# A change to a kernel

A Trainium2 kernel in Tile for eight cores. Each change is traced through the code before it is run; then its result is given, and at the end why.

## The inputs

From the reference program:

~~~python
kernel_name = 'mk_macaron_d1_jaxref_r4_5462de'
~~~

The reference program's inputs, by name, type and shape, before any split over the cores:

~~~text
L0_attn_x: bfloat16 [2, 1024, 512]
L0_attn_Wu: bfloat16 [512, 512]
L0_attn_bu: bfloat16 [512]
L0_attn_Wv: bfloat16 [512, 512]
L0_attn_bv: bfloat16 [512]
L0_attn_Wg1: bfloat16 [128, 512]
L0_attn_bg1: bfloat16 [128]
L0_attn_Wg2: bfloat16 [512, 128]
L0_attn_bg2: bfloat16 [512]
L0_attn_conv_w: bfloat16 [512, 1, 3]
L0_attn_conv_b: bfloat16 [512]
L0_ffn_gate_weight: bfloat16 [8, 512]
L0_ffn_wi: bfloat16 [8, 512, 2048]
L0_ffn_wo: bfloat16 [8, 2048, 512]
~~~

## The kernel

This version passes the check below. Parts that the changes do not touch are left out, as marked.

~~~python
from contextlib import ExitStack
import ml_dtypes
import numpy as np
import concourse.bass as bass
import concourse.tile as tile
from concourse import mybir
DT = mybir.dt
F32, F16, BF16, I32 = DT.float32, DT.float16, DT.bfloat16, DT.int32
ALU = mybir.AluOpType
ACT = mybir.ActivationFunctionType
AX = mybir.AxisListType
ENG = mybir.EngineType
GROUPS = [list(range(8))]
ALL = ("core_a", "core_b", "hbm")
D = 512
CAP = 320
SLOTS = (128, 128, 64)
EPS = 1e-5
def input_shard_spec():
    return {
        "L0_ffn_wi": (ALL, None, None),
        "L0_ffn_wo": (ALL, None, None),
    }
def _const_f16():
    p = np.arange(128)
    neg = -(p[:, None] >= p[None, :]).astype(np.float32)
    iota = np.broadcast_to(p[None, :], (128, 128))
    return np.concatenate([np.eye(128), neg, np.ones((128, 128)), iota, np.full((128, 16), 1025.0)], 1).astype(np.float16)
def _const_f32():
    p = np.arange(128)
    c = np.arange(16)
    tok = c[None, :] * 128 + p[:, None] - 2048
    i3 = np.broadcast_to(np.array([1025, 1026, 1027])[None], (128, 3))
    i8 = np.broadcast_to(np.arange(8)[None] - 8, (128, 8))
    tk2 = np.stack([np.broadcast_to(128.0 * (c[None, :] - 16), (128, 16)), np.broadcast_to(p[:, None], (128, 16))], 2).reshape(128, 32)
    return np.concatenate([tok, i3, i8, np.zeros((128, 16)), tk2], 1).astype(np.float32)
def _const_core():
    out = np.zeros((8, 129), np.float32)
    for r in range(8):
        out[r, 0] = r - 8
        m = np.zeros((8, 12), np.float32)
        for q in range(8):
            if q // 4 != r // 4:
                continue
            m[q, 0:4] = q < r
            m[q, 4:8] = q == r + 1
            m[q, 8:12] = q == r - 1
        out[r, 1:97] = m.reshape(-1)
        cm = np.zeros((2, 16), np.float32)
        for i in range(2):
            cm[i, : 2 * r + i + 1] = 1
        out[r, 97:129] = cm.reshape(-1)
    return np.broadcast_to(out[:, None, :], (8, 128, 129)).copy()
def kernel(tc, ins, outs):
    with tc.manual_schedule(engines={ENG.PE, ENG.DVE, ENG.Activation, ENG.SP}):
        _kernel(tc, ins, outs)
def _kernel(tc, ins, outs):
    nc = tc.nc
    V, S, P, T = nc.vector, nc.scalar, nc.gpsimd, nc.tensor
# ... lines 60 to 65 left out
    def after(inst, prior, sync=False):
        cls = mybir.DependencyClass.Sync if sync else mybir.DependencyClass.NoSync
        tc.add_manual_dep(inst, prior.name, mybir.DependencyInfo(cls, mybir.DependencyReason.DATA), reason="order")
    with ExitStack() as es_:
        sb = es_.enter_context(tc.sbuf_pool(name="sb", bufs=1))
        dr = es_.enter_context(tc.tile_pool(name="dr", bufs=1, space=bass.MemoryType.DRAM))
        ph = es_.enter_context(tc.psum_pool(name="ph", bufs=3))
        po = es_.enter_context(tc.psum_pool(name="po", bufs=2))
        pt = es_.enter_context(tc.psum_pool(name="pt", bufs=2))
        pst = es_.enter_context(tc.psum_pool(name="ps", bufs=1))
        def t_(shape, dt, name):
            return sb.tile(shape, dt, name=name)
        def broadcast(name, pairs, early=300, outs=None):
            sends = []
            outs = outs or [o for o, _, _ in pairs]
            with ExitStack() as st:
                with tc.high_priority(offset=early):
                    cc = st.enter_context(tc.collective(replica_groups=GROUPS, shared_outs=outs, sems=1, stream=name))
                (r,) = cc.sems
                inc = 0
                for o, i, pat in pairs:
                    inc += cc.remote_dma_broadcast_einops(o, i, remote_sem=r, repeat=pat)
                    sends.append(list(nc.all_instructions())[-1])
                    if len(sends) > 1:
                        tc.declare_no_dep(sends[-1], sends[-2], reason="disjoint destinations")
                cc.wait_inc(r, inc, acquire=outs)
            return sends
        def load(eng, dst, src):
            return eng.dma_start(out=dst, in_=src)
        pid = nc.sync.partition_id()
        identb, gwr = t_([128, 128], BF16, "identb"), t_([8, D], BF16, "gwr")
        k16, k32, kc = t_([128, 528], F16, "k16"), t_([128, 75], F32, "k32"), t_([128, 129], F32, "kc")
        xo = t_([128, 2, D], BF16, "xo")
        wi, wo = t_([128, 4, 2048], BF16, "wi"), t_([128, 16, D], BF16, "wo")
        wur, wvr = t_([128, 4, D], BF16, "wur"), t_([128, 4, D], BF16, "wvr")
        wg1r, wg2r = t_([128, D], BF16, "wg1r"), t_([128, 4, 128], BF16, "wg2r")
# ... lines 102 to 109 left out
        def load_wi(g):
            return load(nc.sync, wi[:, :, 512 * g : 512 * g + 512], ins["L0_ffn_wi"][0, :, 512 * g : 512 * g + 512].rearrange("(k p) i -> p k i", p=128)).ins
        def load_wo(g):
            return load(nc.sync, wo[:, 4 * g : 4 * g + 4, :], ins["L0_ffn_wo"][0, 512 * g : 512 * g + 512, :].rearrange("(k p) d -> p k d", p=128)).ins
# ... lines 114 to 116 left out
        for row, nm, k in ((0, "bu", 4), (4, "bv", 4), (8, "bg1", 1), (9, "conv_b", 4)):
            load(nc.sync, vec[row : row + k, :], ins["L0_attn_" + nm][:].rearrange("(k p) -> k p", p=128))
        load(nc.sync, cw[:], ins["L0_attn_conv_w"][:, 0, :].rearrange("(k p) t -> p k t", p=128))
        load(nc.sync, cb[:], ins["L0_attn_conv_b"][:].unsqueeze(0))
        load(nc.sync, bg2[:], ins["L0_attn_bg2"][:].unsqueeze(0))
        load(nc.sync, wg1r[:], ins["L0_attn_Wg1"][:, :])
        load(nc.sync, wg2r[:], ins["L0_attn_Wg2"][:, :].rearrange("(k p) d -> p k d", p=128))
        identh, negl, onesh, iotah = (k16[:, 128 * i : 128 * i + 128] for i in range(4))
        c1025 = k16[:, 512:528]
        tokm, iota3, iota8, zer16 = k32[:, 0:16], k32[:, 16:19], k32[:, 19:27], k32[:, 27:43]
        tk2 = k32[:, 43:75].rearrange("p (c w) -> p c w", w=2)
        pidm8 = kc[:, 0:1]
        cmask = kc[:, 1:97].rearrange("p (q c) -> p q c", q=8)
        colmask = kc[:, 97:129].rearrange("p (i c) -> p i c", i=2)
        onesb = t_([128, 128], BF16, "onesb")
        V.memset(onesb[:], 1.0)
        ones1 = t_([1, 256], F16, "ones1")
        V.memset(ones1[:], 1.0)
        mhalf = t_([128, 2], F32, "mhalf")
# ... lines 136 to 141 left out
        xg = [t_([128, D], BF16, f"xg{j}") for j in range(3)]
        rg = [t_([128, D], F16, f"rg{j}") for j in range(3)]
        sg = [t_([128, 4], F32, f"sg{j}") for j in range(3)]
        for j in range(3):
            V.memset(xg[j][:], 0.0)
        def preload(func):
            S.activation(scr[:], one1[:], func)
        eb = dr.tile([3, 8, 128, D], F16, name="eb")
        nb = [dr.tile([8, 2, 128, D], F16, name="nb")][0]
        sd = dr.tile([8, 2, 128, 4], F32, name="sd")
        xb = dr.tile([8, 2, 128, D], BF16, name="xb")
        gwT = t_([128, 4, 8], BF16, "gwT")
        pg = pt.tile([128, 4, 8], BF16, name="pt_t")
# ... lines 155 to 157 left out
        pgs = pst.tile([128, 64], F32, name="ps_t")
# ... lines 159 to 163 left out
        V.tensor_tensor(glo[:], gwf[:], ghi[:], op=ALU.subtract)
        def stats(src, name):
            mv, st = t_([128, 2], F32, name + "mv"), t_([128, 6], F32, name + "st")
            rs = t_([128, 1], F32, name + "rs")
            V.bn_stats(st[:], src)
            V.bn_aggr(mv[:], st[:])
            V.tensor_scalar(rs[:], mv[:, 1:2], EPS, None, op0=ALU.add)
            pw = P.tensor_tensor(rs[:], rs[:], mhalf[:, 0:1], op=ALU.pow).ins
            return mv, rs, pw
        def gate(lg, name):
            mx, eq, e8 = t_([128, 2], F32, name + "mx"), t_([128, 2, 8], F32, name + "eq"), t_([128, 2], F32, name + "e8")
            V.tensor_reduce(mx[:], lg[:], axis=AX.X, op=ALU.max)
            for i in range(2):
                V.scalar_tensor_tensor(eq[:, i, :], lg[:, i, :], mx[:, i : i + 1], iota8, op0=ALU.is_equal, op1=ALU.mult)
            V.tensor_reduce(e8[:], eq[:], axis=AX.X, op=ALU.min)
            return mx, e8
        def top_prob(ll, mx, rs, name):
            nb_, ex, sm = t_([128, 2], F32, name + "nb"), t_([128, 2, 8], F32, name + "ex"), t_([128, 2], F32, name + "sm")
            for i in range(2):
                V.scalar_tensor_tensor(nb_[:, i : i + 1], mx[:, i : i + 1], -1.0, rs[i], op0=ALU.mult, op1=ALU.mult)
                S.activation(ex[:, i, :], ll[:, i, :], ACT.Exp, bias=nb_[:, i : i + 1], scale=rs[i], accum_out=sm[:, i : i + 1])
            return sm
        def half_inverse(sm, name):
            hp = t_([128, 2], F32, name)
            V.reciprocal(hp[:], sm[:])
            V.tensor_scalar(hp[:], hp[:], 0.5, None, op0=ALU.mult)
            return hp
        c16w = {}
        for w in (1, 6):
            c16w[w] = t_([128, 3, w], F16, f"c16w{w}")
            V.memset(c16w[w][:], 0.0)
            V.memset(c16w[w][:, :, 0:1], 16.0)
        oh = t_([128, 2, 128, 8], F16, "oh")
        ioT = t_([128, 128, 8], F16, "ioT")
        def route(eall, payload, w, dt, name):
            ea = eall[:].rearrange("p r i -> p (r i)")
            m, s = t_([128, 16], F16, name + "m"), t_([128, 16], F16, name + "s")
            pr = pst.tile([128, 64], F32, name="ps_t")
            T.matmul(pr[:, 0:16], onesh, c1025, start=True, stop=False)
            V.tensor_scalar(m[:], ea, pidm8, None, op0=ALU.is_equal)
            V.tensor_tensor_scan(s[:], m[:], zer16, 0.0, op0=ALU.add, op1=ALU.add)
            T.matmul(pr[:, 0:16], negl, m[:], start=False, stop=False)
            T.matmul(pr[:, 0:16], onesh, s[:], start=False, stop=True)
            pay = t_([128, 16, w], dt, name + "pay")
            payload(pay, m)
            hi, lo = t_([128, 16], F16, name + "hi"), t_([128, 16], F16, name + "lo")
            V.tensor_scalar(hi[:], pr[:, 0:16], 1.0 / 128, -127.0 / 256, op0=ALU.mult, op1=ALU.add)
            eq3, r3 = t_([128, 16, 3], dt, name + "eq3"), t_([128, 16, 3, w], dt, name + "r3")
            V.scalar_tensor_tensor(lo[:], hi[:], -128.0, pr[:, 0:16], op0=ALU.mult, op1=ALU.add)
            V.tensor_tensor(eq3[:], hi[:].unsqueeze(2).to_broadcast([128, 16, 3]), iota3.unsqueeze(1).to_broadcast([128, 16, 3]), op=ALU.is_equal)
            P.tensor_tensor(r3[:], eq3[:].unsqueeze(3).to_broadcast([128, 16, 3, w]), pay[:].unsqueeze(2).to_broadcast([128, 16, 3, w]), op=ALU.mult)
            pi = po.tile([128, 3, w], F32, name="po_t")
            T.matmul(pi[:].rearrange("p j w -> p (j w)"), onesh, c16w[w][:].rearrange("p j w -> p (j w)"), start=True, stop=False)
            for g in range(2):
                V.tensor_tensor(oh[:, g], ioT[:], lo[:, 8 * g : 8 * g + 8].unsqueeze(1).to_broadcast([128, 128, 8]), op=ALU.is_equal)
                for c in range(8):
                    T.matmul(pi[:].rearrange("p j w -> p (j w)"), oh[:, g, :, c], r3[:, 8 * g + c].rearrange("p j w -> p (j w)"), start=False, stop=g * 8 + c == 15)
            return pi
        def warm(n, pool=None):
            pool = pool or pst
            pw = pool.tile([128, D], F32, name=pool.name + "_t")
            for _ in range(n):
                T.matmul(pw[:], identh, k16[:, 0:512], start=True, stop=True)
        hT_all = [t_([128, 16, 128], F16, f"hT{j}") for j in range(3)]
        def ffn_all(src, name, finish, filler):
            nTs = {}
            def tr(j):
                n = SLOTS[j]
                ptt = pt.tile([128, 4, 128], F16, name="pt_t")
                for k in range(4):
                    T.transpose(ptt[:, k, 0:n], src[j][0:n, 128 * k : 128 * k + 128], identh[0:n, 0:n])
                nTs[j] = t_([128, 4, 128], F16, f"{name}nT{j}")
                V.tensor_copy(nTs[j][:, 0:2, 0:n], ptt[:, 0:2, 0:n])
                (S.copy if j == 0 else V.tensor_copy)(nTs[j][:, 2:4, 0:n], ptt[:, 2:4, 0:n])
            def up(j, gs):
                n = SLOTS[j]
                for g in gs:
                    pht = ph.tile([128, 4, 128], F32, name="ph_t")
                    for c in range(4):
                        ic = 4 * g + c
                        for k in range(4):
                            T.matmul(pht[:, c, 0:n], wi[:, k, 128 * ic : 128 * ic + 128], nTs[j][:, k, 0:n], start=k == 0, stop=k == 3)
                    S.activation(hT_all[j][:, 4 * g : 4 * g + 4, 0:n], pht[:, :, 0:n], ACT.Gelu)
            def down(j):
                n = SLOTS[j]
                pot = po.tile([128, D], F32, name="po_t")
                for ic in range(16):
                    T.matmul(pot[0:n, :], hT_all[j][:, ic, 0:n], wo[:, ic, :], start=ic == 0, stop=ic == 15)
                finish(j, n, pot)
            tr(0)
            filler()
            up(0, range(3))
            tr(1)
            up(0, [3])
            down(0)
            up(1, range(3))
            tr(2)
            up(1, [3])
            down(1)
            up(2, range(4))
            down(2)
        xT = t_([128, 4, 256], BF16, "xT")
        for i in range(2):
            ptx = pt.tile([128, 4, 128], BF16, name="pt_t")
# ... lines 268 to 276 left out
        plg = pst.tile([128, 2, 8], F32, name="ps_t")
# ... lines 278 to 282 left out
        eall0 = t_([128, 8, 2], F32, "eall0")
        broadcast("ea0", [(eall0[:], e0[:], "R p f -> S p R f")])
        sp0, sall0 = t_([128, 2, 4], BF16, "sp0"), t_([128, 8, 8], BF16, "sall0")
        V.tensor_copy(sp0[:, :, 0:2], ms0[:])
        sent0 = V.tensor_tensor(sp0[:, :, 2:4], ms0[:], sp0[:, :, 0:2], op=ALU.subtract).ins
        after(load_wi(1), sent0, sync=True)
# ... lines 289 to 294 left out
        for src, dst in ((wur, wuT),):
            for k in range(4):
                pw = pt.tile([128, 4, 128], BF16, name="pt_t")
# ... lines 298 to 302 left out
        sm0 = top_prob(lgs, mx0, [ms0[:, i, 1:2] for i in range(2)], "p0")
        Oo = t_([128, 2, 8], F16, "Oo")
        V.tensor_tensor(Oo[:], e0[:].unsqueeze(2).to_broadcast([128, 2, 8]), iota8.unsqueeze(1).to_broadcast([128, 2, 8]), op=ALU.is_equal)
        def pay0(pay, m):
            P.tensor_tensor(pay[:, :, 0:2], tk2, m[:].unsqueeze(2).to_broadcast([128, 16, 2]), op=ALU.mult)
            P.tensor_tensor(pay[:, :, 2:6], sall0[:].rearrange("p r (i w) -> p (r i) w", i=2), m[:].unsqueeze(2).to_broadcast([128, 16, 4]), op=ALU.mult)
        pi0 = route(eall0, pay0, 6, BF16, "r0")
        idx0 = t_([128, 3], I32, "idx0")
        with nc.allow_low_precision(reason="exact integers"):
            V.tensor_reduce(idx0[:], pi0[:, :, 0:2], axis=AX.X, op=ALU.add)
        ms3 = t_([128, 3, 2], F32, "ms3")
        preload(ACT.Gelu)
        V.tensor_reduce(ms3[:], pi0[:, :, 2:6].rearrange("p j (h w) -> p j w h", h=2), axis=AX.X, op=ALU.add)
        for j in range(3):
            n = SLOTS[j]
            P.indirect_dma_start(out=xg[j][0:n, :], out_offset=None, in_=x, in_offset=bass.IndirectOffsetOnAxis(ap=idx0[0:n, j : j + 1], axis=0), bounds_check=2047, oob_is_err=False)
        wg1T, wg2T = t_([128, 4, 128], BF16, "wg1T"), t_([128, 4, 128], BF16, "wg2T")
        bias = t_([128, 16], F32, "bias")
        pv = pt.tile([128, 16], BF16, name="pt_t")
        T.transpose(pv[:], vec[:], identb[0:16, 0:16])
        vecT = t_([128, 16], BF16, "vecT")
        S.copy(bias[:], pv[:])
        S.copy(vecT[:], pv[:])
        pm = po.tile([128, 5, 8], F32, name="po_t")
# ... lines 327 to 333 left out
        pw = pt.tile([128, 4, 128], BF16, name="pt_t")
# ... lines 335 to 337 left out
        pw = pt.tile([128, 4, 128], BF16, name="pt_t")
# ... lines 339 to 348 left out
        prk = pst.tile([128, 2, 8], F32, name="ps_t")
# ... lines 350 to 352 left out
        ng = [t_([128, D], F16, f"ng{j}") for j in range(3)]
        es = [t_([128, D], F16, f"es{j}") for j in range(3)]
        normed = []
        def norm_slots(j):
            n = SLOTS[j]
            normed.append(V.tensor_scalar(ng[j][0:n, :], xg[j][0:n, :], ms3[0:n, j, 0:1], ms3[0:n, j, 1:2], op0=ALU.subtract, op1=ALU.mult).ins)
        norm_slots(0)
        warm(4, ph)
        after(load_wo(0), normed[0], sync=True)
# ... lines 362 to 364 left out
        def own_slots():
            orr, ork, keep = t_([128, 2, 8], F32, "orr"), t_([128, 2], F32, "ork"), t_([128, 2], F32, "keep")
            V.tensor_tensor(orr[:], prk[:], Oo[:], op=ALU.mult)
            V.tensor_reduce(ork[:], orr[:], axis=AX.X, op=ALU.add)
            V.tensor_scalar(keep[:], ork[:], float(CAP), None, op0=ALU.is_lt)
            V.tensor_tensor(hp0[:], hp0[:], keep[:], op=ALU.mult)
            q1, q2 = t_([128, 2], F32, "q1"), t_([128, 2], F32, "q2")
            V.tensor_scalar(q1[:], ork[:], 128.0, 896.0, op0=ALU.is_ge, op1=ALU.mult)
            V.tensor_scalar(q2[:], ork[:], 256.0, 896.0, op0=ALU.is_ge, op1=ALU.mult)
            V.tensor_tensor(q1[:], q1[:], q2[:], op=ALU.add)
            V.tensor_tensor(q1[:], q1[:], ork[:], op=ALU.add)
            V.scalar_tensor_tensor(q2[:], e0[:], 128.0, q1[:], op0=ALU.mult, op1=ALU.add)
            V.scalar_tensor_tensor(q1[:], q2[:], 1024.0, keep[:], op0=ALU.add, op1=ALU.mult)
            ridx = t_([128, 2], I32, "ridx")
            V.tensor_copy(ridx[:], q1[:])
            return ridx
        identf = t_([128, 128], F32, "identf")
        cwf, dg = t_([128, 4, 3], F32, "cwf"), t_([128, 3, 4, 128], F16, "dg")
        tgh = t_([128, 3, 4, 8], F16, "tgh")
        got = {}
        def fin1(j, n, pot):
            V.tensor_copy(es[j][0:n, :], pot[0:n, :])
            broadcast(f"eb{j}", [(eb[j, :, 0:n, :], es[j][0:n, :], "R p f -> S R p f")])
        mgh = t_([128, 4, 8], F16, "mgh")
        cgh, cgl = t_([1, 2, 8], F16, "cgh"), t_([1, 2, 8], F16, "cgl")
        idx8, ss = t_([128, 8], I32, "idx8"), t_([128, 2, 4], F32, "ss")
        def fill1():
            norm_slots(1)
            norm_slots(2)
            V.memset(idx8[:], 2048)
            V.memset(ss[:], 0.0)
            V.tensor_copy(mgh[:], pm[:, 0:4, :])
            for i in range(2):
                V.tensor_copy(cgh[:, i, :], pm[0:1, 4, :])
                V.tensor_tensor(cgl[:, i, :], pm[0:1, 4, :], cgh[:, i, :], op=ALU.subtract)
            got["ridx"] = own_slots()
            V.tensor_copy(identf[:], identh)
            V.tensor_copy(cwf[:], cw[:])
            V.tensor_tensor(tgh[:], gwf[:].unsqueeze(1).to_broadcast([128, 3, 4, 8]), cwf[:].rearrange("p k a -> p a k").unsqueeze(3).to_broadcast([128, 3, 4, 8]), op=ALU.mult)
            for a in range(3):
                for k in range(4):
                    V.tensor_scalar(dg[:, a, k, :], identh, cwf[:, k, a : a + 1], None, op0=ALU.mult)
            for q in range(3):
                V.memset(rg[q][:], 0.0)
                V.memset(sg[q][:], 0.0)
        ffn_all(ng, "a", fin1, fill1)
        for src, dst in ((wvr, wvT),):
            for k in range(4):
                pw = pt.tile([128, 4, 128], BF16, name="pt_t")
                for r in range(4):
                    T.transpose(pw[:, r, :], src[:, r, 128 * k : 128 * k + 128], identb[:])
                S.copy(dst[:, k, :], pw[:].rearrange("p r c -> p (r c)"))
        preload(ACT.Sigmoid)
# ... lines 418 to 421 left out
        x1, x1p = t_([128, 2, D], F32, "x1"), [t_([128, 2, D], BF16, f"x1p{q}") for q in range(2)]
        x1T = [t_([128, 2, 4, 128], BF16, f"x1T{q}") for q in range(2)]
        n1, nT = t_([128, 2, D], F16, "n1"), t_([128, 4, 258], F16, "nT")
# ... lines 425 to 427 left out
        pot2 = [po.tile([128, D], F32, name="po_t") for i in range(2)]
        def x1_part(i, q, copy):
            T.matmul(pot2[i][:], identb[:], x1p[q][:, i, :], start=False, stop=False)
            ptf = ph.tile([128, 4, 128], BF16, name="ph_t")
            for k in range(4):
                T.transpose(ptf[:, k, :], x1p[q][:, i, 128 * k : 128 * k + 128], identb[:])
            return lambda: copy(x1T[q][:, i], ptf[:])
        def norm_part(i):
            ptn = pt.tile([128, 4, 128], F16, name="pt_t")
            for k in range(4):
                T.transpose(ptn[:, k, :], n1[:, i, 128 * k : 128 * k + 128], identh)
            S.copy(nT[:, :, 1 + 128 * i : 129 + 128 * i], ptn[:])
# ... lines 440 to 462 left out
        plg2 = pst.tile([128, 2, 8], F32, name="ps_t")
        def conv(i, a):
            for k in range(4):
                T.matmul(pot2[i][:, 128 * k : 128 * k + 128], nT[:, k, 128 * i + a : 128 * i + a + 128], dg[:, a, k, :], start=False, stop=False)
        def conv_gate(i, a):
            for k in range(4):
                T.matmul(plg2[:, i, :], nT[:, k, 128 * i + a : 128 * i + a + 128], tgh[:, a, k, :], start=False, stop=False)
        def proj(pht, w, c):
            for b in range(2):
                rc = 2 * c + b
                for k in range(4):
                    T.matmul(pht[:, b, :], w[:, k, 128 * rc : 128 * rc + 128], nTc[:, k, :], start=k == 0, stop=k == 3)
# ... lines 475 to 477 left out
        pht = ph.tile([128, 2, 256], F32, name="ph_t")
# ... lines 479 to 482 left out
        pu = [ph.tile([128, 2, 256], F32, name="ph_t")]
        proj(pu[0], wuT, 0)
        gt = t_([128, 4, 256], F32, "gt")
        for c in range(2):
            pgt = ph.tile([128, 2, 256], F32, name="ph_t")
# ... lines 488 to 493 left out
        pu.append(pt.tile([128, 2, 256], F32, name="pt_t"))
# ... lines 495 to 500 left out
        vb = t_([128, 4, 256], F32, "vb")
        for c in range(2):
            pht = pt.tile([128, 2, 256], F32, name="pt_t") if c == 0 else ph.tile([128, 2, 256], F32, name="ph_t")
# ... lines 504 to 538 left out
        for i in range(2):
            for rc in range(4):
                T.matmul(plg2[:, i, :], go[:, rc, 128 * i : 128 * i + 128], mgh[:, rc, :], start=False, stop=False)
        T.matmul(plg2f, ones1[:, 0:128], cgl[:].rearrange("p i e -> p (i e)"), start=False, stop=True)
        for rc in range(4):
            T.matmul(pot2[1][:], go[:, rc, 128:256], wuT[:, rc, :], start=False, stop=rc == 3)
        rsnd = t_([128, 2, D], F16, "rsnd")
        x2b = t_([128, 2, D], BF16, "x2b")
        ln2 = [stats(pot2[0][:], "s20")]
        mx2, e2 = gate(plg2, "g2")
        eall2 = t_([128, 8, 2], F32, "eall2")
        broadcast("ea2", [(eall2[:], e2[:], "R p f -> S p R f")])
        def rows(i):
            mv2, rs2, _ = ln2[i]
            V.tensor_scalar(rsnd[:, i, :], pot2[i][:], mv2[:, 0:1], rs2[:, 0:1], op0=ALU.subtract, op1=ALU.mult)
            S.copy(x2b[:, i, :], pot2[i][:])
        def nb_pairs():
            rows(0)
            yield nb[:, 0], rsnd[:, 0, :], "R p f -> S R p f"
            ln2.append(stats(pot2[1][:], "s21"))
            rows(1)
            yield nb[:, 1], rsnd[:, 1, :], "R p f -> S R p f"
        nb_sends = broadcast("nb", nb_pairs(), outs=[nb[:]])
        lg2 = t_([128, 2, 8], F32, "lg2")
        V.tensor_copy(lg2[:], plg2[:])
        sm2 = top_prob(lg2, mx2, [ln2[i][1][:, 0:1] for i in range(2)], "p2")
        preload(ACT.Gelu)
        def pay2(pay, m):
            P.tensor_tensor(pay[:, :, 0], tokm, m[:], op=ALU.mult)
        pi2 = route(eall2, pay2, 1, F16, "r2")
        idx2 = t_([128, 3], I32, "idx2")
        V.tensor_copy(idx2[:], pi2[:, :, 0])
        V.tensor_copy(idx8[:, 0:3], idx2[:])
        hp2 = half_inverse(sm2, "hp2")
        V.tensor_copy(ss[:, :, 0], hp2[:])
        for i in range(2):
            V.reciprocal(ss[:, i, 1:2], ln2[i][1][:])
            V.tensor_copy(ss[:, i, 2:3], ln2[i][0][:, 0:1])
        warm(19)
        def pull(dst, src, j):
            n = SLOTS[j]
            return P.indirect_dma_start(out=dst[j][0:n, :], out_offset=None, in_=src, in_offset=bass.IndirectOffsetOnAxis(ap=idx2[0:n, j : j + 1], axis=0), bounds_check=2047, oob_is_err=False).ins
        nbf = nb[:].rearrange("r i p f -> (r i p) f")
        ib = t_([128, 8, 8], I32, "ib")
        xs = [t_([128, 8, D], BF16, f"xs{i}") for i in range(2)]
        sends = []
        for i in range(2):
            half = D // 2 if i == 0 else D
            sends += broadcast(f"xb{i}", [(xs[i][:, :, c : c + half], x2b[:, i, c : c + half], "R p f -> S p R f") for c in range(0, D, half)], outs=[xs[i][:]])
            nc.sync.dma_start(out=out.rearrange("(r i p) d -> p i r d", i=2, p=128)[:, i], in_=xs[i][:])
        after(sends[0], nb_sends[1])
        g0 = pull(rg, nbf, 0)
        after(g0, sends[0])
        g1 = pull(rg, nbf, 1)
        g2 = pull(rg, nbf, 2)
        snds = broadcast("sd", [
            (sd[:].rearrange("r i p f -> r p i f"), ss[:], "R p i f -> S R p i f"),
            (ib[:], idx8[:].rearrange_multi_partition("(q p) f -> q p f", p=16), "R q p f -> S (R p) q f"),
        ])
        after(snds[0], g2)
        after(sends[1], snds[1])
        after(sends[1], g1, sync=True)
        after(sends[2], sends[1])
        sdf = sd[:].rearrange("r i p f -> (r i p) f")
        for j in range(3):
            after(pull(sg, sdf, j), sends[2])
        fs = [t_([128, D], BF16, f"fs{j}") for j in range(3)]
        y = [t_([128, D], F32, f"y{j}") for j in range(3)]
        fr = [t_([128, SLOTS[j] // 16, D], BF16, f"fr{j}") for j in range(3)]
        trig, scat = [], []
        def fin3(j, n, pot):
            V.tensor_scalar(y[j][0:n, :], rg[j][0:n, :], sg[j][0:n, 1:2], sg[j][0:n, 2:3], op0=ALU.mult, op1=ALU.add)
            V.scalar_tensor_tensor(fs[j][0:n, :], pot[0:n, :], sg[j][0:n, 0:1], y[j][0:n, :], op0=ALU.mult, op1=ALU.add)
            trig.append(broadcast(f"fr{j}", [(fr[j][:], fs[j][0:n, :].rearrange_multi_partition("(q p) f -> q p f", p=16), "R q p f -> S (R p) q f")])[0])
            group = []
            for q in range(n // 16):
                sc = P.indirect_dma_start(out=out, out_offset=bass.IndirectOffsetOnAxis(ap=ib[:, q, j : j + 1], axis=0), in_=fr[j][:, q, :], in_offset=None, bounds_check=2047, oob_is_err=False).ins
                tc.declare_no_dep(sc, group="scatter", reason="slots hold distinct tokens")
                tc.add_to_no_dep_group("scatter", sc)
                group.append(sc)
            scat.append(group)
        ffn_all(rg, "c", fin3, lambda: None)
        for j, k in ((1, 4), (2, 3)):
            after(trig[j], scat[j - 1][k - 1])
            after(scat[j - 1][k], trig[j])
~~~

## The check

Each version is built for the chip and then run in the instruction-level simulator with its race detector on. The run must end, and the outputs must be finite and agree with the reference within bounds. A version can fail by a data race, a semaphore race, a deadlock, NaN or inf, wrong values, a read of memory that it has not written, or a refusal by the build. The simulator fills memory that was never written with NaN and refuses most reads of bytes that still belong to an earlier tile. Tile gives a tile its slot at its first write; tiles of one tag take their slots in the order in which the code first writes them, while other ready work may be reordered; a deadlock over slots is found when the kernel is built.

## Change 1, to the kernel above

~~~diff
--- before.py
+++ after.py
@@ -24,16 +24,14 @@
 def _const_f16():
     p = np.arange(128)
     neg = -(p[:, None] >= p[None, :]).astype(np.float32)
-    iota = np.broadcast_to(p[None, :], (128, 128))
-    return np.concatenate([np.eye(128), neg, np.ones((128, 128)), iota, np.full((128, 16), 1025.0)], 1).astype(np.float16)
+    iota = np.broadcast_to(p[None, :] + 1, (128, 128))
+    return np.concatenate([np.eye(128), neg, np.ones((128, 128)), iota], 1).astype(np.float16)
 def _const_f32():
     p = np.arange(128)
     c = np.arange(16)
-    tok = c[None, :] * 128 + p[:, None] - 2048
-    i3 = np.broadcast_to(np.array([1025, 1026, 1027])[None], (128, 3))
     i8 = np.broadcast_to(np.arange(8)[None] - 8, (128, 8))
     tk2 = np.stack([np.broadcast_to(128.0 * (c[None, :] - 16), (128, 16)), np.broadcast_to(p[:, None], (128, 16))], 2).reshape(128, 32)
-    return np.concatenate([tok, i3, i8, np.zeros((128, 16)), tk2], 1).astype(np.float32)
+    return np.concatenate([i8, np.zeros((128, 16)), tk2], 1).astype(np.float32)
 def _const_core():
     out = np.zeros((8, 129), np.float32)
     for r in range(8):
@@ -94,7 +92,7 @@
             return eng.dma_start(out=dst, in_=src)
         pid = nc.sync.partition_id()
         identb, gwr = t_([128, 128], BF16, "identb"), t_([8, D], BF16, "gwr")
-        k16, k32, kc = t_([128, 528], F16, "k16"), t_([128, 75], F32, "k32"), t_([128, 129], F32, "kc")
+        k16, k32, kc = t_([128, 512], F16, "k16"), t_([128, 56], F32, "k32"), t_([128, 129], F32, "kc")
         xo = t_([128, 2, D], BF16, "xo")
         wi, wo = t_([128, 4, 2048], BF16, "wi"), t_([128, 16, D], BF16, "wo")
         wur, wvr = t_([128, 4, D], BF16, "wur"), t_([128, 4, D], BF16, "wvr")
@@ -122,9 +120,8 @@
         load(nc.sync, wg1r[:], ins["L0_attn_Wg1"][:, :])
         load(nc.sync, wg2r[:], ins["L0_attn_Wg2"][:, :].rearrange("(k p) d -> p k d", p=128))
         identh, negl, onesh, iotah = (k16[:, 128 * i : 128 * i + 128] for i in range(4))
-        c1025 = k16[:, 512:528]
-        tokm, iota3, iota8, zer16 = k32[:, 0:16], k32[:, 16:19], k32[:, 19:27], k32[:, 27:43]
-        tk2 = k32[:, 43:75].rearrange("p (c w) -> p c w", w=2)
+        iota8, zer16 = k32[:, 0:8], k32[:, 8:24]
+        tk2 = k32[:, 24:56].rearrange("p (c w) -> p c w", w=2)
         pidm8 = kc[:, 0:1]
         cmask = kc[:, 1:97].rearrange("p (q c) -> p q c", q=8)
         colmask = kc[:, 97:129].rearrange("p (i c) -> p i c", i=2)
@@ -140,7 +137,7 @@
         V.memset(one1[:], 1.0)
         scr = t_([128, 1], F32, "scr")
         xg = [t_([128, D], BF16, f"xg{j}") for j in range(3)]
-        rg = [t_([128, D], F16, f"rg{j}") for j in range(3)]
+        rg = [None] + [t_([128, D], F16, f"rg{j}") for j in (1, 2)]
         sg = [t_([128, 4], F32, f"sg{j}") for j in range(3)]
         for j in range(3):
             V.memset(xg[j][:], 0.0)
@@ -149,7 +146,6 @@
         eb = dr.tile([3, 8, 128, D], F16, name="eb")
         nb = [dr.tile([8, 2, 128, D], F16, name="nb")][0]
         sd = dr.tile([8, 2, 128, 4], F32, name="sd")
-        xb = dr.tile([8, 2, 128, D], BF16, name="xb")
         gwT = t_([128, 4, 8], BF16, "gwT")
         pg = pt.tile([128, 4, 8], BF16, name="pt_t")
         for k in range(4):
@@ -189,79 +185,64 @@
             V.tensor_scalar(hp[:], hp[:], 0.5, None, op0=ALU.mult)
             return hp
         c16w = {}
-        for w in (1, 6):
-            c16w[w] = t_([128, 3, w], F16, f"c16w{w}")
+        for w in (2, 6):
+            c16w[w] = t_([128, w], F16, f"c16w{w}")
             V.memset(c16w[w][:], 0.0)
-            V.memset(c16w[w][:, :, 0:1], 16.0)
-        oh = t_([128, 2, 128, 8], F16, "oh")
+            V.memset(c16w[w][:, 0:1], 16.0)
+        oh = [t_([128, 2, n, 8], F16, f"oh{j}") for j, n in enumerate(SLOTS)]
         ioT = t_([128, 128, 8], F16, "ioT")
-        def route(eall, payload, w, dt, name):
+        def ranks(eall, name):
             ea = eall[:].rearrange("p r i -> p (r i)")
             m, s = t_([128, 16], F16, name + "m"), t_([128, 16], F16, name + "s")
+            rk = t_([128, 3, 8, 2], F16, name + "rk")
             pr = pst.tile([128, 64], F32, name="ps_t")
-            T.matmul(pr[:, 0:16], onesh, c1025, start=True, stop=False)
             V.tensor_scalar(m[:], ea, pidm8, None, op0=ALU.is_equal)
             V.tensor_tensor_scan(s[:], m[:], zer16, 0.0, op0=ALU.add, op1=ALU.add)
-            T.matmul(pr[:, 0:16], negl, m[:], start=False, stop=False)
+            T.matmul(pr[:, 0:16], negl, m[:], start=True, stop=False)
             T.matmul(pr[:, 0:16], onesh, s[:], start=False, stop=True)
-            pay = t_([128, 16, w], dt, name + "pay")
-            payload(pay, m)
-            hi, lo = t_([128, 16], F16, name + "hi"), t_([128, 16], F16, name + "lo")
-            V.tensor_scalar(hi[:], pr[:, 0:16], 1.0 / 128, -127.0 / 256, op0=ALU.mult, op1=ALU.add)
-            eq3, r3 = t_([128, 16, 3], dt, name + "eq3"), t_([128, 16, 3, w], dt, name + "r3")
-            V.scalar_tensor_tensor(lo[:], hi[:], -128.0, pr[:, 0:16], op0=ALU.mult, op1=ALU.add)
-            V.tensor_tensor(eq3[:], hi[:].unsqueeze(2).to_broadcast([128, 16, 3]), iota3.unsqueeze(1).to_broadcast([128, 16, 3]), op=ALU.is_equal)
-            P.tensor_tensor(r3[:], eq3[:].unsqueeze(3).to_broadcast([128, 16, 3, w]), pay[:].unsqueeze(2).to_broadcast([128, 16, 3, w]), op=ALU.mult)
-            pi = po.tile([128, 3, w], F32, name="po_t")
-            T.matmul(pi[:].rearrange("p j w -> p (j w)"), onesh, c16w[w][:].rearrange("p j w -> p (j w)"), start=True, stop=False)
-            for g in range(2):
-                V.tensor_tensor(oh[:, g], ioT[:], lo[:, 8 * g : 8 * g + 8].unsqueeze(1).to_broadcast([128, 128, 8]), op=ALU.is_equal)
-                for c in range(8):
-                    T.matmul(pi[:].rearrange("p j w -> p (j w)"), oh[:, g, :, c], r3[:, 8 * g + c].rearrange("p j w -> p (j w)"), start=False, stop=g * 8 + c == 15)
+            V.scalar_tensor_tensor(rk[:, 0].rearrange("p r i -> p (r i)"), pr[:, 0:16], 1.0, m[:], op0=ALU.add, op1=ALU.mult)
+            return rk
+        def one_hot(rk, j, i):
+            n = SLOTS[j]
+            if j and i == 0:
+                V.tensor_scalar(rk[:, j], rk[:, 0], -128.0 * j, None, op0=ALU.add)
+            V.tensor_tensor(oh[j][:, i], ioT[:, 0:n], rk[:, j, :, i].unsqueeze(1).to_broadcast([128, n, 8]), op=ALU.is_equal)
+        def slot_sums(j, pay, w, halves=(0, 1), pi=None):
+            n = SLOTS[j]
+            if pi is None:
+                pi = po.tile([128, w], F32, name="po_t")
+                T.matmul(pi[0:n, :], onesh[:, 0:n], c16w[w][:], start=True, stop=False)
+            for i in halves:
+                for r in range(8):
+                    T.matmul(pi[0:n, :], oh[j][:, i, :, r], pay[:, 2 * r + i, :], start=False, stop=i == 1 and r == 7)
             return pi
         def warm(n, pool=None):
             pool = pool or pst
             pw = pool.tile([128, D], F32, name=pool.name + "_t")
             for _ in range(n):
                 T.matmul(pw[:], identh, k16[:, 0:512], start=True, stop=True)
-        hT_all = [t_([128, 16, 128], F16, f"hT{j}") for j in range(3)]
-        def ffn_all(src, name, finish, filler):
-            nTs = {}
-            def tr(j):
-                n = SLOTS[j]
-                ptt = pt.tile([128, 4, 128], F16, name="pt_t")
-                for k in range(4):
-                    T.transpose(ptt[:, k, 0:n], src[j][0:n, 128 * k : 128 * k + 128], identh[0:n, 0:n])
-                nTs[j] = t_([128, 4, 128], F16, f"{name}nT{j}")
-                V.tensor_copy(nTs[j][:, 0:2, 0:n], ptt[:, 0:2, 0:n])
-                (S.copy if j == 0 else V.tensor_copy)(nTs[j][:, 2:4, 0:n], ptt[:, 2:4, 0:n])
-            def up(j, gs):
-                n = SLOTS[j]
-                for g in gs:
-                    pht = ph.tile([128, 4, 128], F32, name="ph_t")
-                    for c in range(4):
-                        ic = 4 * g + c
-                        for k in range(4):
-                            T.matmul(pht[:, c, 0:n], wi[:, k, 128 * ic : 128 * ic + 128], nTs[j][:, k, 0:n], start=k == 0, stop=k == 3)
-                    S.activation(hT_all[j][:, 4 * g : 4 * g + 4, 0:n], pht[:, :, 0:n], ACT.Gelu)
-            def down(j):
-                n = SLOTS[j]
-                pot = po.tile([128, D], F32, name="po_t")
-                for ic in range(16):
-                    T.matmul(pot[0:n, :], hT_all[j][:, ic, 0:n], wo[:, ic, :], start=ic == 0, stop=ic == 15)
-                finish(j, n, pot)
-            tr(0)
-            filler()
-            up(0, range(3))
-            tr(1)
-            up(0, [3])
-            down(0)
-            up(1, range(3))
-            tr(2)
-            up(1, [3])
-            down(1)
-            up(2, range(4))
-            down(2)
+        def rows_T(src, nT, lo, n, split=False):
+            ptt = pt.tile([128, 4, 128], F16, name="pt_t")
+            for k in range(4):
+                T.transpose(ptt[:, k, 0:n], src[0:n, 128 * k : 128 * k + 128], identh[0:n, 0:n])
+            V.tensor_copy(nT[:, 0:2, lo : lo + n], ptt[:, 0:2, 0:n])
+            (S.copy if split else V.tensor_copy)(nT[:, 2:4, lo : lo + n], ptt[:, 2:4, 0:n])
+        def up(nT, hT, n, gs):
+            cpb = 4 if n <= 128 else 2
+            for g in gs:
+                pht = ph.tile([128, cpb, 512 // cpb], F32, name="ph_t")
+                for c in range(cpb):
+                    ic = cpb * g + c
+                    for k in range(4):
+                        T.matmul(pht[:, c, 0:n], wi[:, k, 128 * ic : 128 * ic + 128], nT[:, k, 0:n], start=k == 0, stop=k == 3)
+                S.activation(hT[:, cpb * g : cpb * g + cpb, 0:n], pht[:, :, 0:n], ACT.Gelu)
+        def down(hT, lo, n):
+            pot = po.tile([128, D], F32, name="po_t")
+            for ic in range(16):
+                T.matmul(pot[0:n, :], hT[:, ic, lo : lo + n], wo[:, ic, :], start=ic == 0, stop=ic == 15)
+            return pot
+        nT0, nT12 = t_([128, 4, 128], F16, "nT0"), t_([128, 4, 192], F16, "nT12")
+        hT0, hT12 = t_([128, 16, 128], F16, "hT0"), t_([128, 16, 192], F16, "hT12")
         xT = t_([128, 4, 256], BF16, "xT")
         for i in range(2):
             ptx = pt.tile([128, 4, 128], BF16, name="pt_t")
@@ -303,19 +284,40 @@
         sm0 = top_prob(lgs, mx0, [ms0[:, i, 1:2] for i in range(2)], "p0")
         Oo = t_([128, 2, 8], F16, "Oo")
         V.tensor_tensor(Oo[:], e0[:].unsqueeze(2).to_broadcast([128, 2, 8]), iota8.unsqueeze(1).to_broadcast([128, 2, 8]), op=ALU.is_equal)
-        def pay0(pay, m):
-            P.tensor_tensor(pay[:, :, 0:2], tk2, m[:].unsqueeze(2).to_broadcast([128, 16, 2]), op=ALU.mult)
-            P.tensor_tensor(pay[:, :, 2:6], sall0[:].rearrange("p r (i w) -> p (r i) w", i=2), m[:].unsqueeze(2).to_broadcast([128, 16, 4]), op=ALU.mult)
-        pi0 = route(eall0, pay0, 6, BF16, "r0")
-        idx0 = t_([128, 3], I32, "idx0")
-        with nc.allow_low_precision(reason="exact integers"):
-            V.tensor_reduce(idx0[:], pi0[:, :, 0:2], axis=AX.X, op=ALU.add)
-        ms3 = t_([128, 3, 2], F32, "ms3")
+        pay0, tkb = t_([128, 16, 6], BF16, "pay0"), t_([128, 16, 2], BF16, "tkb")
+        P.tensor_copy(tkb[:], tk2)
+        P.tensor_copy(pay0[:, :, 0:2], tk2)
+        P.tensor_copy(pay0[:, :, 2:6], sall0[:].rearrange("p r (i w) -> p (r i) w", i=2))
+        idx0, ms3 = t_([128, 3], I32, "idx0"), t_([128, 3, 2], F32, "ms3")
+        def slot_index(dst, pi, n):
+            with nc.allow_low_precision(reason="exact integers"):
+                V.tensor_reduce(dst, pi[0:n, 0:2], axis=AX.X, op=ALU.add)
+        def slot_stats(j, pi):
+            n = SLOTS[j]
+            V.tensor_reduce(ms3[0:n, j, :], pi[0:n, 2:6].rearrange("p (h w) -> p w h", h=2), axis=AX.X, op=ALU.add)
+        def pull0(j):
+            n = SLOTS[j]
+            P.indirect_dma_start(out=xg[j][0:n, :], out_offset=None, in_=x, in_offset=bass.IndirectOffsetOnAxis(ap=idx0[0:n, j : j + 1], axis=0), bounds_check=2047, oob_is_err=False)
+        rk0 = ranks(eall0, "r0")
+        one_hot(rk0, 0, 0)
+        one_hot(rk0, 0, 1)
+        pi0 = slot_sums(0, pay0, 6)
+        one_hot(rk0, 2, 0)
+        slot_index(idx0[:, 0:1], pi0, 128)
+        pull0(0)
+        one_hot(rk0, 1, 0)
+        one_hot(rk0, 1, 1)
+        pi1 = slot_sums(1, pay0, 6)
+        slot_stats(0, pi0)
         preload(ACT.Gelu)
-        V.tensor_reduce(ms3[:], pi0[:, :, 2:6].rearrange("p j (h w) -> p j w h", h=2), axis=AX.X, op=ALU.add)
-        for j in range(3):
-            n = SLOTS[j]
-            P.indirect_dma_start(out=xg[j][0:n, :], out_offset=None, in_=x, in_offset=bass.IndirectOffsetOnAxis(ap=idx0[0:n, j : j + 1], axis=0), bounds_check=2047, oob_is_err=False)
+        one_hot(rk0, 2, 1)
+        slot_index(idx0[:, 1:2], pi1, 128)
+        pull0(1)
+        pi2 = slot_sums(2, pay0, 6)
+        slot_stats(1, pi1)
+        slot_index(idx0[0:64, 2:3], pi2, 64)
+        pull0(2)
+        slot_stats(2, pi2)
         wg1T, wg2T = t_([128, 4, 128], BF16, "wg1T"), t_([128, 4, 128], BF16, "wg2T")
         bias = t_([128, 16], F32, "bias")
         pv = pt.tile([128, 16], BF16, name="pt_t")
@@ -378,7 +380,6 @@
             ridx = t_([128, 2], I32, "ridx")
             V.tensor_copy(ridx[:], q1[:])
             return ridx
-        identf = t_([128, 128], F32, "identf")
         cwf, dg = t_([128, 4, 3], F32, "cwf"), t_([128, 3, 4, 128], F16, "dg")
         tgh = t_([128, 3, 4, 8], F16, "tgh")
         got = {}
@@ -387,27 +388,35 @@
             broadcast(f"eb{j}", [(eb[j, :, 0:n, :], es[j][0:n, :], "R p f -> S R p f")])
         mgh = t_([128, 4, 8], F16, "mgh")
         cgh, cgl = t_([1, 2, 8], F16, "cgh"), t_([1, 2, 8], F16, "cgl")
-        idx8, ss = t_([128, 8], I32, "idx8"), t_([128, 2, 4], F32, "ss")
+        ss = t_([128, 2, 4], F32, "ss")
         def fill1():
             norm_slots(1)
             norm_slots(2)
-            V.memset(idx8[:], 2048)
             V.memset(ss[:], 0.0)
             V.tensor_copy(mgh[:], pm[:, 0:4, :])
             for i in range(2):
                 V.tensor_copy(cgh[:, i, :], pm[0:1, 4, :])
                 V.tensor_tensor(cgl[:, i, :], pm[0:1, 4, :], cgh[:, i, :], op=ALU.subtract)
             got["ridx"] = own_slots()
-            V.tensor_copy(identf[:], identh)
             V.tensor_copy(cwf[:], cw[:])
             V.tensor_tensor(tgh[:], gwf[:].unsqueeze(1).to_broadcast([128, 3, 4, 8]), cwf[:].rearrange("p k a -> p a k").unsqueeze(3).to_broadcast([128, 3, 4, 8]), op=ALU.mult)
             for a in range(3):
                 for k in range(4):
                     V.tensor_scalar(dg[:, a, k, :], identh, cwf[:, k, a : a + 1], None, op0=ALU.mult)
             for q in range(3):
-                V.memset(rg[q][:], 0.0)
+                if q:
+                    V.memset(rg[q][:], 0.0)
                 V.memset(sg[q][:], 0.0)
-        ffn_all(ng, "a", fin1, fill1)
+        rows_T(ng[0], nT0, 0, 128, split=True)
+        fill1()
+        up(nT0, hT0, 128, range(4))
+        rows_T(ng[1], nT12, 0, 128)
+        rows_T(ng[2], nT12, 128, 64)
+        up(nT12, hT12, 192, [0])
+        fin1(0, 128, down(hT0, 0, 128))
+        up(nT12, hT12, 192, range(1, 8))
+        fin1(1, 128, down(hT12, 0, 128))
+        fin1(2, 64, down(hT12, 128, 64))
         for src, dst in ((wvr, wvT),):
             for k in range(4):
                 pw = pt.tile([128, 4, 128], BF16, name="pt_t")
@@ -543,81 +552,132 @@
         for rc in range(4):
             T.matmul(pot2[1][:], go[:, rc, 128:256], wuT[:, rc, :], start=False, stop=rc == 3)
         rsnd = t_([128, 2, D], F16, "rsnd")
-        x2b = t_([128, 2, D], BF16, "x2b")
         ln2 = [stats(pot2[0][:], "s20")]
         mx2, e2 = gate(plg2, "g2")
         eall2 = t_([128, 8, 2], F32, "eall2")
         broadcast("ea2", [(eall2[:], e2[:], "R p f -> S p R f")])
+        nbs = [t_([128, 8, D], F16, f"nbs{i}") for i in range(2)]
         def rows(i):
             mv2, rs2, _ = ln2[i]
             V.tensor_scalar(rsnd[:, i, :], pot2[i][:], mv2[:, 0:1], rs2[:, 0:1], op0=ALU.subtract, op1=ALU.mult)
-            S.copy(x2b[:, i, :], pot2[i][:])
-        def nb_pairs():
-            rows(0)
-            yield nb[:, 0], rsnd[:, 0, :], "R p f -> S R p f"
-            ln2.append(stats(pot2[1][:], "s21"))
-            rows(1)
-            yield nb[:, 1], rsnd[:, 1, :], "R p f -> S R p f"
-        nb_sends = broadcast("nb", nb_pairs(), outs=[nb[:]])
+        rows(0)
+        sends = broadcast("nb0", [(nbs[0][:], rsnd[:, 0, :], "R p f -> S p R f")])
+        ln2.append(stats(pot2[1][:], "s21"))
+        rows(1)
+        for c in (0, 256):
+            sends += broadcast(f"nb1{c}", [(nbs[1][:, :, c : c + 256], rsnd[:, 1, c : c + 256], "R p f -> S p R f")])
+        rk2 = ranks(eall2, "r2")
+        one_hot(rk2, 0, 0)
+        one_hot(rk2, 0, 1)
         lg2 = t_([128, 2, 8], F32, "lg2")
         V.tensor_copy(lg2[:], plg2[:])
         sm2 = top_prob(lg2, mx2, [ln2[i][1][:, 0:1] for i in range(2)], "p2")
         preload(ACT.Gelu)
-        def pay2(pay, m):
-            P.tensor_tensor(pay[:, :, 0], tokm, m[:], op=ALU.mult)
-        pi2 = route(eall2, pay2, 1, F16, "r2")
-        idx2 = t_([128, 3], I32, "idx2")
-        V.tensor_copy(idx2[:], pi2[:, :, 0])
-        V.tensor_copy(idx8[:, 0:3], idx2[:])
+        one_hot(rk2, 2, 0)
+        one_hot(rk2, 2, 1)
         hp2 = half_inverse(sm2, "hp2")
         V.tensor_copy(ss[:, :, 0], hp2[:])
         for i in range(2):
             V.reciprocal(ss[:, i, 1:2], ln2[i][1][:])
             V.tensor_copy(ss[:, i, 2:3], ln2[i][0][:, 0:1])
-        warm(19)
+        one_hot(rk2, 1, 0)
+        one_hot(rk2, 1, 1)
+        nbd = broadcast("nbd", [(nb[:, i], rsnd[:, i, :], "R p f -> S R p f") for i in range(2)], outs=[nb[:]])
+        sst = t_([128, 8, 2, 4], F32, "sst")
+        sds = broadcast("sd", [
+            (sst[:].rearrange("p r i f -> p r (i f)"), ss[:].rearrange("p i f -> p (i f)"), "R p f -> S p R f"),
+            (sd[:].rearrange("r i p f -> r p i f"), ss[:], "R p i f -> S R p i f"),
+        ], outs=[sst[:], sd[:]])
+        after(nbd[0], sends[2])
+        after(sds[0], nbd[0])
+        after(nbd[1], sds[1])
+        psel = [ph.tile([128, 2, 128], F32, name="ph_t") for _ in range(2)]
+        zer1 = t_([1, 128], F16, "zer1")
+        P.memset(zer1[:], 0.0)
+        for q in range(2):
+            T.matmul(psel[q][:].rearrange("p k n -> p (k n)"), zer1[:], ones1[:], start=True, stop=False)
+        def select(i, q):
+            for r in range(8):
+                for k in range(2):
+                    T.matmul(psel[q][:, k, :], nbs[i][:, r, 256 * q + 128 * k : 256 * q + 128 * k + 128], oh[0][:, i, :, r], start=False, stop=i == 1 and r == 7 and k == 1)
+        select(0, 0)
+        select(0, 1)
+        pi2 = [slot_sums(0, tkb, 2), None, slot_sums(2, tkb, 2)]
+        warm(4)
+        select(1, 0)
+        V.tensor_copy(nT0[:, 0:2, :], psel[0][:])
+        select(1, 1)
+        S.copy(nT0[:, 2:4, :], psel[1][:])
+        idx2 = t_([128, 3], I32, "idx2")
+        slot_index(idx2[:, 0:1], pi2[0], 128)
+        slot_index(idx2[0:64, 2:3], pi2[2], 64)
         def pull(dst, src, j):
             n = SLOTS[j]
             return P.indirect_dma_start(out=dst[j][0:n, :], out_offset=None, in_=src, in_offset=bass.IndirectOffsetOnAxis(ap=idx2[0:n, j : j + 1], axis=0), bounds_check=2047, oob_is_err=False).ins
         nbf = nb[:].rearrange("r i p f -> (r i p) f")
-        ib = t_([128, 8, 8], I32, "ib")
+        sdf = sd[:].rearrange("r i p f -> (r i p) f")
         xs = [t_([128, 8, D], BF16, f"xs{i}") for i in range(2)]
-        sends = []
-        for i in range(2):
-            half = D // 2 if i == 0 else D
-            sends += broadcast(f"xb{i}", [(xs[i][:, :, c : c + half], x2b[:, i, c : c + half], "R p f -> S p R f") for c in range(0, D, half)], outs=[xs[i][:]])
-            nc.sync.dma_start(out=out.rearrange("(r i p) d -> p i r d", i=2, p=128)[:, i], in_=xs[i][:])
-        after(sends[0], nb_sends[1])
-        g0 = pull(rg, nbf, 0)
-        after(g0, sends[0])
-        g1 = pull(rg, nbf, 1)
-        g2 = pull(rg, nbf, 2)
-        snds = broadcast("sd", [
-            (sd[:].rearrange("r i p f -> r p i f"), ss[:], "R p i f -> S R p i f"),
-            (ib[:], idx8[:].rearrange_multi_partition("(q p) f -> q p f", p=16), "R q p f -> S (R p) q f"),
-        ])
-        after(snds[0], g2)
-        after(sends[1], snds[1])
-        after(sends[1], g1, sync=True)
-        after(sends[2], sends[1])
-        sdf = sd[:].rearrange("r i p f -> (r i p) f")
-        for j in range(3):
-            after(pull(sg, sdf, j), sends[2])
-        fs = [t_([128, D], BF16, f"fs{j}") for j in range(3)]
-        y = [t_([128, D], F32, f"y{j}") for j in range(3)]
-        fr = [t_([128, SLOTS[j] // 16, D], BF16, f"fr{j}") for j in range(3)]
+        outv = out.rearrange("(r i p) d -> p i r d", i=2, p=128)
+        def base(i, r):
+            if r % 4 == 3:
+                S.activation(xs[i][:, r, :], nbs[i][:, r, :], ACT.Identity, bias=sst[:, r, i, 2:3], scale=sst[:, r, i, 1:2])
+                nc.sync.dma_start(out=outv[:, i, r - 3 : r + 1], in_=xs[i][:, r - 3 : r + 1, :])
+            else:
+                V.tensor_scalar(xs[i][:, r, :], nbs[i][:, r, :], sst[:, r, i, 1:2], sst[:, r, i, 2:3], op0=ALU.mult, op1=ALU.add)
+        fs = [t_([128, D + 2], BF16, f"fs{j}") for j in range(3)]
+        y = [x1[:, 0, :], x1[:, 1, :], vb[:, 0:2, :].rearrange("p k n -> p (k n)")]
         trig, scat = [], []
-        def fin3(j, n, pot):
-            V.tensor_scalar(y[j][0:n, :], rg[j][0:n, :], sg[j][0:n, 1:2], sg[j][0:n, 2:3], op0=ALU.mult, op1=ALU.add)
-            V.scalar_tensor_tensor(fs[j][0:n, :], pot[0:n, :], sg[j][0:n, 0:1], y[j][0:n, :], op0=ALU.mult, op1=ALU.add)
-            trig.append(broadcast(f"fr{j}", [(fr[j][:], fs[j][0:n, :].rearrange_multi_partition("(q p) f -> q p f", p=16), "R q p f -> S (R p) q f")])[0])
+        def fin3(j, pot, cuts):
+            n = SLOTS[j]
+            V.scalar_tensor_tensor(fs[j][0:n, 0:D], pot[0:n, :], sg[j][0:n, 0:1], y[j][0:n], op0=ALU.mult, op1=ALU.add)
             group = []
-            for q in range(n // 16):
-                sc = P.indirect_dma_start(out=out, out_offset=bass.IndirectOffsetOnAxis(ap=ib[:, q, j : j + 1], axis=0), in_=fr[j][:, q, :], in_offset=None, bounds_check=2047, oob_is_err=False).ins
-                tc.declare_no_dep(sc, group="scatter", reason="slots hold distinct tokens")
-                tc.add_to_no_dep_group("scatter", sc)
-                group.append(sc)
+            for lo, hi in cuts:
+                fr = t_([128, (hi - lo) // 16, D + 2], BF16, f"fr{j}{lo}")
+                trig.append(broadcast(f"fr{j}{lo}", [(fr[:], fs[j][lo:hi, :].rearrange_multi_partition("(q p) f -> q p f", p=16), "R q p f -> S (R p) q f")])[0])
+                for q in range((hi - lo) // 16):
+                    sc = P.indirect_dma_start(out=out, out_offset=bass.IndirectOffsetOnAxis(ap=fr[:, q, D : D + 2].bitcast(I32), axis=0), in_=fr[:, q, 0:D], in_offset=None, bounds_check=2047, oob_is_err=False).ins
+                    tc.declare_no_dep(sc, group="scatter", reason="slots hold distinct tokens")
+                    tc.add_to_no_dep_group("scatter", sc)
+                    group.append(sc)
             scat.append(group)
-        ffn_all(rg, "c", fin3, lambda: None)
-        for j, k in ((1, 4), (2, 3)):
-            after(trig[j], scat[j - 1][k - 1])
-            after(scat[j - 1][k], trig[j])
+        def keep_index(j):
+            n = SLOTS[j]
+            V.tensor_copy(fs[j][0:n, D : D + 2].bitcast(I32), idx2[0:n, j : j + 1])
+        def base_rows(j, src):
+            n = SLOTS[j]
+            V.tensor_scalar(y[j][0:n], src, sg[j][0:n, 1:2], sg[j][0:n, 2:3], op0=ALU.mult, op1=ALU.add)
+        up(nT0, hT0, 128, [0])
+        pi2[1] = slot_sums(1, tkb, 2)
+        slot_index(idx2[:, 1:2], pi2[1], 128)
+        keep_index(0)
+        for i in range(2):
+            for r in range(4):
+                base(i, r)
+        pull(sg, sdf, 0)
+        up(nT0, hT0, 128, [1])
+        up(nT0, hT0, 128, [2])
+        for i in range(2):
+            for r in range(4, 8):
+                base(i, r)
+        up(nT0, hT0, 128, [3])
+        for j in (1, 2):
+            pull(rg, nbf, j)
+            pull(sg, sdf, j)
+            keep_index(j)
+        pn = pt.tile([128, 4, 128], F16, name="pt_t")
+        for k in range(4):
+            T.transpose(pn[:, k, :], nT0[:, k, :], identh)
+        base_rows(0, pn[:].rearrange("p k d -> p (k d)"))
+        fin3(0, down(hT0, 0, 128), ((0, 64), (64, 128)))
+        rows_T(rg[1], nT0, 0, 128)
+        base_rows(1, rg[1][:, :])
+        up(nT0, hT12, 128, range(4))
+        fin3(1, down(hT12, 0, 128), ((0, 128),))
+        rows_T(rg[2], nT0, 0, 64)
+        base_rows(2, rg[2][0:64, :])
+        up(nT0, hT0, 64, range(4))
+        fin3(2, down(hT0, 0, 64), ((0, 64),))
+        after(trig[1], trig[0])
+        for t, j, k in ((2, 1, 4), (3, 2, 3)):
+            after(trig[t], scat[j - 1][k - 1])
+            after(scat[j - 1][k], trig[t])
~~~

### Trace

**Step 1. Hunks in order.**
- Constants: `iota` becomes 1..128; `c1025`, `tok` and `i3` go; k16 is 512 wide, k32 56.
- `rg[0]` becomes None and `xb` goes.
- `route` splits into `ranks` (pst `ps_t`), `one_hot` and `slot_sums` (po `po_t`); `oh` becomes three tiles.
- `ffn_all` splits into `rows_T`, `up` and `down`, with nT0/nT12 and hT0/hT12.
- First routing runs per slot group; `idx0` and `ms3` are written by column.
- `identf` and `idx8` go; the first FFN is rewritten.
- The tail: `nbs` broadcasts into SBUF, `ranks(eall2)` placed early, `psel` in ph, one-hot selection, `base` output rows, index carried in `fs`, new Pool ordering.

**Step 2. Constants.** k32 is 8+16+32 = 56, sliced 0:8, 8:24, 24:56. k16 is 4·128 = 512. Nothing printed still uses `c1025`, `tokm` or `iota3`. `tkb` holds multiples of 128 down to −2048 and 0..127, all exact in BF16.

**Step 3. Do ranks match the shifted iota?** `negl` as lhsT gives minus the count of m at partitions ≥ i in column c; `onesh` times s adds the count through column c. The result is the zero-based rank. `op0=ALU.add, op1=ALU.mult` makes it (rank+1)·m, so unselected tokens hold 0. For j=0 rank 0 gives 1, matching the first iota value; rank 127 gives 128. For j=2, rank 256 gives 257−256 = 1, and unselected tokens give −256. `one_hot(rk0, 2, 0)` writes `rk[:, 2]` for both i, so `one_hot(rk0, 2, 1)` finds it written. That ioT follows `iotah` lies in left-out lines.

**Step 4. slot_sums and the empty slot.** `onesh[:, 0:n]` against c16w contracts 128 partitions: 128·16 = 2048 in column 0. A filled slot adds 128(c−16) and p, giving the token; an empty slot gives 2048, which bounds_check=2047 drops. The group has one `start=True`, over the whole output, and disjoint groups sit in separate po tiles. Column order `2 * r + i` is the order of "p (r i)".

**Step 5. po slots in the first routing (bufs=2).** pi0 and pi1 fill both. pi2's first matmul needs pi0 released; `slot_stats(0, pi0)` is traced earlier. pm needs pi1, whose last read `slot_stats(1, pi1)` is also earlier. idx0 and ms3 rows 64..127 of column 2 are unwritten, but `pull0(2)` and `norm_slots(2)` take 0:64 only.

**Step 6. First FFN.** For n=192, cpb=2, so pht is [128,2,256] F32, 2048 bytes, one bank; g runs 0..7 and ic 0..15. `rows_T(ng[2], nT12, 128, 64)` fills columns 128..191. `down(hT12, 128, 64)` reads those. All names are written before use.

**Step 7. The ps slot in the tail.** pst has bufs=1 and every tile there is named `ps_t`; ph 3 + po 2 + pt 2 + ps 1 is 8 banks, and the Trainium skill's PSUM page gives 8 banks per partition, so there is one physical slot. Who holds it when `rk2 = ranks(eall2, "r2")` is traced? `plg2 = pst.tile([128, 2, 8], F32, name="ps_t")`. Its readers are `gate(plg2, "g2")`, earlier, and `V.tensor_copy(lg2[:], plg2[:])`. In the diff that copy now stands after `rk2 = ranks(...)`, `one_hot(rk2, 0, 0)` and `one_hot(rk2, 0, 1)`. Before the change it stood ahead of `pi2 = route(eall2, ...)`.

Run it. PE: `T.matmul(pr[:, 0:16], negl, m[:], start=True, stop=False)` is pr's first write, so pr must take the slot there. The slot is free only after every accessor of plg2, the lg2 copy included. DVE in code order: m, scan s, then `V.scalar_tensor_tensor(rk[:, 0]..., pr[:, 0:16], ...)`, which needs both pr matmuls; then two one_hots that need rk; then the lg2 copy. Thus lg2 copy waits behind rk, rk waits for pr, pr waits for lg2 copy.

**Step 8. Can DVE take the lg2 copy ahead?** The kernel runs under `tc.manual_schedule(engines={ENG.PE, ENG.DVE, ENG.Activation, ENG.SP})`, which names DVE and PE; Pool alone among the compute engines is absent. That reads as those engines keeping the written order, and the explicit ordering of broadcasts and indirect DMAs with `after` fits Pool being the one left to the scheduler. Also, `warm(4, ph)` while prk is live borrows another pool rather than ps, as that order would require. Under it the cycle cannot be broken. Were DVE freely reordered, the copy would be ready and the cycle would vanish; the printed lines point the other way. On the chip the Vector queue is strict FIFO by the PSUM page, so the emitted order binds.

**Step 9. Remaining tail, PSUM.** pot2's two po tiles are read last by `rows(1)` and its stats, ahead of `slot_sums(0, tkb, 2)`. pi2[1] needs pi2[0], released by `slot_index(idx2[:, 0:1], ...)`, traced before. The zero matmul with `zer1` and `ones1` (K=1, N=256) sets both halves of each psel bank, then `start=False` adds. M is 128 features, N 128 slots, matching nT0's layout; q=1, k=1 reads features 384..511. `warm(4)` needs pr released, whose last read is in ranks.

**Step 10. Remaining tail, data.** The index column: `fs[j][0:n, D : D + 2].bitcast(I32)` starts at byte 1024, a multiple of 4; `keep_index` writes it before each `fin3`. `fr` rows are 1028 bytes, so offsets stay multiples of 4. y aliases x1 and vb; those tiles are tracked. Row r=3 and r=7 of `base` issue the output DMA after four rows are written.

**Step 11. Remaining tail, Pool order.** `sends` has three entries, so `sends[2]` exists; nbd[0], sds[0], sds[1], nbd[1] form a line. trig has four entries: 2 after scat[0][3], scat[0][4] after 2; 3 after scat[1][2], scat[1][3] after 3. No loop. nbs adds 16 KiB while several tiles go; the SBUF total cannot be formed from the printed lines.

**Step 12. Weighing.** The data arithmetic closes everywhere examined. The one open fault is step 7: a single ps slot held by plg2, whose last read is written behind a DVE instruction that needs the next holder. It holds on every schedule that keeps DVE in code order, and the slot cycle should be found when the kernel is built. The forecast is a deadlock; the remaining doubt is how strictly the manual schedule orders DVE, plus the unseen SBUF total.

Verdict before the run: it deadlocks (chance of passing: 13 in 100).

### Result

The version deadlocked.

~~~text
concourse.bass_interp.DeadlockException: Deadlock detected!
Tile ps_t_1146 (needed by I-1149, InstMatmult from kernel.py::201) is waiting for a slot of tag 'ps_t' (without tag= or offset=, a tile's tag is its name) of pool 'ps' (bufs=1); all of that tag's slots are held by ps_t_891.
If the tiles on a line above must be live at the same time, raise bufs= for their tag or give some of them another tag.
Core 0, ins I-1150, InstMatmult from kernel.py::202 deadlocked waiting for instruction I-1149, InstMatmult from kernel.py::201 to start in instruction I-1150
Core 0, ins I-1151, InstTensorScalarPtr from kernel.py::203 deadlocked waiting for instruction I-1150, InstMatmult from kernel.py::202 to complete in instruction I-1151
Core 0, ins I-1152, InstTensorTensor from kernel.py::209 deadlocked waiting for instruction I-1151, InstTensorScalarPtr from kernel.py::203 to complete in instruction I-1152
Core 0, ins I-1153, InstTensorTensor from kernel.py::209 deadlocked waiting for instruction I-1151, InstTensorScalarPtr from kernel.py::203 to complete in instruction I-1153
Core 0, ins I-1153, InstTensorTensor from kernel.py::209 deadlocked waiting for instruction I-1152, InstTensorTensor from kernel.py::209 to start in instruction I-1153
Core 0, ins I-1155, InstTensorCopy from kernel.py::573 deadlocked waiting for instruction I-1153, InstTensorTensor from kernel.py::209 to start in instruction I-1155
Core 0, ins I-1159, InstTensorScalarPtr from kernel.py::179 deadlocked waiting for instruction I-1155, InstTensorCopy from kernel.py::573 to start in instruction I-1159
Core 0, ins I-1160, InstActivation from kernel.py::180 deadlocked waiting for instruction I-1155, InstTensorCopy from kernel.py::573 to complete in instruction I-1160
Core 0, ins I-1160, InstActivation from kernel.py::180 deadlocked waiting for instruction I-1159, InstTensorScalarPtr from kernel.py::179 to complete in instruction I-1160
Core 0, ins I-1161, InstTensorScalarPtr from kernels/til
~~~

## Trying a fix

Step 7 found this fault. `ps_t_891` is `plg2`, whose last read is I-1155 (line 573), the `lg2` copy. `ps_t_1146` is `pr`, wanted by I-1149 (line 201). I-1155 stands behind I-1153 in DVE order. The copy must precede `ranks(eall2, "r2")`; the message is cut at its end.

~~~diff
--- before.py
+++ after.py
@@ -567,9 +567,9 @@
         for c in (0, 256):
             sends += broadcast(f"nb1{c}", [(nbs[1][:, :, c : c + 256], rsnd[:, 1, c : c + 256], "R p f -> S p R f")])
+        lg2 = t_([128, 2, 8], F32, "lg2")
+        V.tensor_copy(lg2[:], plg2[:])
         rk2 = ranks(eall2, "r2")
         one_hot(rk2, 0, 0)
         one_hot(rk2, 0, 1)
-        lg2 = t_([128, 2, 8], F32, "lg2")
-        V.tensor_copy(lg2[:], plg2[:])
         sm2 = top_prob(lg2, mx2, [ln2[i][1][:, 0:1] for i in range(2)], "p2")
         preload(ACT.Gelu)
~~~

With the copy written first, `plg2` has no reader behind `pr`, so the single `ps` slot is released before I-1149 needs it. The copy depends only on matmuls written earlier, so it adds no cycle and no space. The tail after this point has not run: the Pool order made by the `after` calls, the new `psel` groups and the index carried in `fs` could still hide a fault, though the slots and counts traced there close. Chance of passing: 77 in 100.

The patched version passed the check.

The run confirms that writing the `lg2` copy ahead of `ranks(eall2, "r2")` cures the deadlock for the check, and that no further fault shows there; the patched version was not run on a chip. It gives up only the place of `ranks` and two `one_hot` calls ahead of that copy. The new Pool order and the index in `fs` passed with the rest, but no run tested either alone. The word "must" in the text of the try is stricter than the rule: it would also break the cycle to write the copy anywhere ahead of I-1151, the first DVE instruction that reads `pr`, or to let one of the two tiles take a free slot of another tag.

## Why change 1 failed

The deciding rule: a tile takes its slot at its first write, and when all of its tag's slots are held, that write waits for every accessor of the old holder, while DVE, named in `manual_schedule`, keeps code order. The slot rule is given under "The check"; the wait for the held slot and DVE's order are shown by the message. In the passing kernel the copy stood before `pi2 = route(eall2, pay2, 1, F16, "r2")`, which protected the same single slot.

On a chip. The build stops while the instructions are being ordered, so no program exists and nothing reaches a chip.

The trace in hindsight. Steps 7 and 8 decided it, and both hold. Step 9 misnames one extent: the `zer1` matmul writes 256 F32 columns, which are both halves of each `psel` tile but only half of a 2 KiB bank; nothing in the result turns on it.

Step 8 inferred DVE's order from the `manual_schedule` line and left some doubt. The message settles it: I-1155 waits for I-1153 "to start". The SBUF total that step 11 could not form fits, since the patched version passed. The data arithmetic of steps 2 to 6 met no objection in that run, though no run tested a step of it alone. Step 3's claim about `ioT` rested on left-out lines. No second fault showed.

To carry over. When a change moves a read or a tile's first write under a tag whose slots can all be held, list the remaining accesses of the tile whose slot the new one needs. Check that none of them waits for the new tile, whether directly, through the code order of an in-order engine, or through a chain over several engines.
